# A change to a kernel

A Trainium2 kernel in Tile for eight cores. Each change is traced through the code before it is run; then its result is given, and at the end why.

## The inputs

From the reference program:

~~~python
kernel_name = 'mk_perceiver_d1_seqx_r2_023283'
~~~

The reference program's inputs, by name, type and shape, before any split over the cores:

~~~text
x: bfloat16 [64, 32, 512]
ctx_768: bfloat16 [64, 257, 384]
L0_xattn_Wq: bfloat16 [512, 1024]
L0_xattn_Wk: bfloat16 [384, 1024]
L0_xattn_Wv: bfloat16 [384, 1024]
L0_xattn_Wo: bfloat16 [1024, 512]
L0_xattn_bo: bfloat16 [512]
L0_attn_Wq: bfloat16 [512, 1024]
L0_attn_Wk: bfloat16 [512, 1024]
L0_attn_Wv: bfloat16 [512, 1024]
L0_attn_Wo: bfloat16 [1024, 512]
L0_attn_rel_bias_emb: bfloat16 [32, 16]
L0_ffn_clip_x: bfloat16 [1]
L0_ffn_clip_down: bfloat16 [1]
L0_ffn_w_gate: bfloat16 [1408, 512]
L0_ffn_w_up: bfloat16 [1408, 512]
L0_ffn_w_down: bfloat16 [512, 1408]
~~~

## The kernel

This version passes the check below.

~~~python
import contextlib
import math
import ml_dtypes
import numpy as np
import concourse.tile as tile
from concourse import mybir
from concourse.replica_groups import get_cc_xor_peer_info
BF = mybir.dt.bfloat16
F32 = mybir.dt.float32
AF = mybir.ActivationFunctionType
OP = mybir.AluOpType
AX = mybir.AxisListType
GROUPS = [list(range(8))]
MAGIC = 12582912.0
OFF = 1536.0
F16 = mybir.dt.float16
def input_shard_spec():
    a = ("core_a", "core_b", "hbm")
    return {
        "x": (a, None, None),
        "ctx_768": (a, None, None),
        "L0_ffn_w_gate": (a, None),
        "L0_ffn_w_up": (a, None),
        "L0_ffn_w_down": (a, None),
    }
def _bucket(rp):
    nb = 16
    out = nb if rp > 0 else 0
    n = abs(rp)
    max_exact = nb // 2
    if n < max_exact:
        return out + n
    v = max_exact + int(
        np.float32(np.log(np.float32(n) / np.float32(max_exact)))
        / np.float32(math.log(128 / max_exact))
        * np.float32(nb - max_exact)
    )
    return out + min(v, nb - 1)
def _consts():
    ident = np.eye(128, dtype=np.float32)
    p = np.arange(128)
    bsel = (p[:, None] % 32 == np.arange(32)[None, :]).astype(np.float32)
    m4 = (p[:, None] // 32 == np.arange(4)[None, :]).astype(np.float32)
    mb = (p[:, None] % 4 == np.arange(4)[None, :]).astype(np.float32)
    m16 = ((p[:, None] // 4) % 16 == np.arange(16)[None, :]).astype(np.float32)
    oh = np.zeros((128, 64), np.float32)
    for m in range(63):
        oh[_bucket(31 - m), m] = 1.0
    rep = np.zeros((128, 128), np.float32)
    rep[0:32] = (np.arange(32)[:, None] == np.arange(128)[None, :] % 32)
    return np.concatenate([ident, bsel, m4, mb, m16, oh, rep], axis=1)
def kernel(tc: tile.TileContext, ins: dict, outs: list) -> None:
    nc = tc.nc
    out = outs[0]
    V, S, T, G = nc.vector, nc.scalar, nc.tensor, nc.gpsimd
    cn = _consts()
    cd = nc.inline_tensor(cn.astype(ml_dtypes.bfloat16), name="cpack")
    cf = nc.inline_tensor(np.eye(128, dtype=np.float32), name="cident")
    NCN = cn.shape[1]
    pools = []
    def enter(p):
        v = p.__enter__()
        pools.append(p)
        return v
    W = enter(tc.sbuf_pool(name="w", bufs=1))
    K = enter(tc.sbuf_pool(name="k", bufs=2))
    D = enter(tc.tile_pool(name="d", bufs=1, space=tile.bass.MemoryType.DRAM))
    PP = enter(tc.psum_pool(name="pp", bufs=1))
    BANKS = {"s": 3, "t": 1, "u": 2, "b": 2}
    streams = {"pre": "ub", "w": "ssst", "mid": "b", "A": "b", "A2": "bbt", "B": "susus", "F": "susbsubt"}
    turn = dict.fromkeys(streams, 0)
    def pa(shape, dt=F32, name="pa", st="mid", tag=None):
        if tag is None:
            tag = streams[st][turn[st] % len(streams[st])]
            turn[st] += 1
        return PP.tile(shape, dt, tag=tag, name=name, bufs=BANKS[tag])
    pid = nc.sync.partition_id()
    wz = W.tile([128, 512], BF, name="wz", tag="wz")
    G.memset(wz[:], 0.0)
    def warm(n, w=512, tag=None):
        p = pa([128, 512], name="pwarm", st="pre", tag=tag)
        for _ in range(n):
            T.matmul(out=p[:, 0:w], lhsT=wz[:, 0:128], rhs=wz[:, 0:w], start=True, stop=True)
    S.preload_act_table_set("exp_and_others")
    warm(13)
    early = W.tile([128, 12288], BF, name="early", tag="early")
    wq = early[:, 0:4096].rearrange("p (k c) -> p k c", k=4)
    wk = early[:, 4096:7168].rearrange("p (k c) -> p k c", k=3)
    wkT = early[:, 7168:10240].rearrange("p (j d) -> p j d", j=8)
    qT = early[:, 10240:12288].rearrange("p (j t) -> p j t", j=8)
    x_sb = W.tile([128, 2, 512], BF, name="x_sb")
    nc.sync.dma_start(out=x_sb[:], in_=ins["x"].rearrange("(n b) s d -> (b s) n d", n=2))
    cst = W.tile([128, NCN], BF, name="cst")
    nc.scalar.dma_start(out=cst[:], in_=cd[:, :])
    ident = cst[:, 0:128]
    bsel = cst[:, 128:160]
    m4 = cst[:, 160:164]
    mb = cst[:, 164:168]
    m16 = cst[:, 168:184]
    ohr = cst[:, 184:248]
    rep = cst[:, 248:376]
    def wsrc(key):
        return ins[key].rearrange("(k p) c -> p k c", p=128)
    def wload(key, kchunks, cols, name, tag=None):
        t = W.tile([128, kchunks, cols], BF, name=name, tag=tag or name)
        nc.sync.dma_start(out=t[:], in_=wsrc(key))
        return t
    for i in range(2):
        nc.sync.dma_start(out=wq[:, 2 * i:2 * i + 2, :], in_=wsrc("L0_xattn_Wq")[:, 2 * i:2 * i + 2, :])
    for i in range(3):
        nc.sync.dma_start(out=wk[:, i:i + 1, :], in_=wsrc("L0_xattn_Wk")[:, i:i + 1, :])
    ctx = ins["ctx_768"]
    ctxn = W.tile([128, 8, 2, 384], BF, name="ctxn", tag="ctxn")
    ctxl = W.tile([8, 384], BF, name="ctxl")
    nc.scalar.dma_start(out=ctxl[:], in_=ctx[:, 256, :])
    def ctx_load(b):
        nc.sync.dma_start(out=ctxn[:, b:b + 2], in_=ctx[b:b + 2, 0:256, :].rearrange("b (p k) d -> p b k d", k=2))
    ctx_load(0)
    raw = W.tile([128, 2048], BF, name="raw", tag="raw")
    wr = raw[0:88, :].rearrange("p (n h) -> p n h", n=4)
    wg_r = wr[:, 0:2, :]
    wu_r = wr[:, 2:4, :]
    nc.sync.dma_start(out=wg_r, in_=ins["L0_ffn_w_gate"].rearrange("(n p) h -> p n h", p=88))
    nc.sync.dma_start(out=wu_r, in_=ins["L0_ffn_w_up"].rearrange("(n p) h -> p n h", p=88))
    for b in range(2, 8, 2):
        ctx_load(b)
    wv = wload("L0_xattn_Wv", 3, 1024, "wv")
    wo = wload("L0_xattn_Wo", 8, 512, "wo", tag="wo")
    bo = W.tile([128, 512], BF, name="bo")
    nc.scalar.dma_start(out=bo[:], in_=ins["L0_xattn_bo"][:].partition_broadcast(128))
    identf = W.tile([128, 128], F32, name="identf")
    nc.scalar.dma_start(out=identf[:], in_=cf[:, :])
    clips = W.tile([128, 2], BF, name="clips")
    nc.scalar.dma_start(out=clips[:, 0:1], in_=ins["L0_ffn_clip_x"][:].partition_broadcast(128))
    nc.scalar.dma_start(out=clips[:, 1:2], in_=ins["L0_ffn_clip_down"][:].partition_broadcast(128))
    emb = W.tile([32, 16], BF, name="emb")
    nc.scalar.dma_start(out=emb[:], in_=ins["L0_attn_rel_bias_emb"][:, :])
    aq = wload("L0_attn_Wq", 4, 1024, "aq")
    ak = wload("L0_attn_Wk", 4, 1024, "ak")
    av = wload("L0_attn_Wv", 4, 1024, "av")
    ao = wload("L0_attn_Wo", 8, 512, "ao")
    wd_r = W.tile([64, 1, 1408], BF, name="wd_r", tag="x3")
    nc.sync.dma_start(out=wd_r[:, 0, :], in_=ins["L0_ffn_w_down"][:, :])
    nhalf = W.tile([128, 2], F32, name="nhalf")
    G.memset(nhalf[:], -0.5)
    offs = W.tile([128, 1], F32, name="offs")
    G.memset(offs[:], OFF)
    plm = []
    for tt in range(2):
        t = W.tile([128, 4, 32], BF, name=f"plm{tt}")
        G.memset(t[:], 0.0)
        plm.append(t)
    def ln_stats(xt, nm):
        st = K.tile([128, 6], F32, name="st" + nm, bufs=1)
        mv = K.tile([128, 2], F32, name="mv" + nm, bufs=1)
        ve = K.tile([128, 1], F32, name="ve" + nm, bufs=1)
        rs = K.tile([128, 1], F32, name="rs" + nm, bufs=1)
        V.bn_stats(out=st[:], in_=xt)
        V.bn_aggr(out=mv[:], in_=st[:])
        V.tensor_scalar_add(ve[:], mv[:, 1:2], 1e-5)
        G.tensor_tensor(out=rs[:], in0=ve[:], in1=nhalf[:, 0:1], op=OP.pow)
        return mv[:, 0:1], rs[:]
    def cp(eng, dst, src):
        if eng is S:
            S.copy(out=dst, in_=src)
        else:
            V.tensor_copy(dst, src)
    def transpose_to(dst, src, eng, st, n=4):
        p = pa([128, n, 128], BF, name="ptr", st=st)
        for k in range(n):
            T.transpose(out=p[:, k, :], in_=src[:, k * 128:(k + 1) * 128], identity=ident)
        cp(eng, dst, p[:])
    xnT = W.tile([128, 4, 256], BF, name="xnT", tag="xnT")
    for tt in range(2):
        mu, rs = ln_stats(x_sb[:, tt, :], f"a{tt}")
        xn = K.tile([128, 512], BF, name="xn", tag=f"xn{tt}", bufs=1)
        V.tensor_scalar(out=xn[:], in0=x_sb[:, tt, :], scalar1=mu, scalar2=rs, op0=OP.subtract, op1=OP.mult)
        transpose_to(xnT[:, :, tt * 128:(tt + 1) * 128], xn, (V, S)[tt], "pre")
    xs = {}
    def make_q(half, jq, st):
        ts = slice(half * 128, half * 128 + 128)
        p = pa([128, 4, 128], name="pq", st=st)
        for jj in range(4):
            j = jq * 4 + jj
            for k in range(4):
                xs["q"] = T.matmul(out=p[:, jj, :], lhsT=wq[:, k, j * 128:(j + 1) * 128], rhs=xnT[:, k, ts], start=(k == 0), stop=(k == 3))
        if jq:
            S.mul(out=qT[:, jq * 4:jq * 4 + 4, ts], in_=p[:], mul=0.125)
        else:
            V.tensor_scalar_mul(qT[:, jq * 4:jq * 4 + 4, ts], p[:], 0.125)
    make_q(0, 0, "pre")
    make_q(0, 1, "pre")
    for j2 in range(4):
        p = pa([128, 2, 384], BF, name="pwk", st="w")
        for jj in range(2):
            j = j2 * 2 + jj
            for c in range(3):
                with tc.issue_after(xs["q"].ins):
                    T.transpose(out=p[:, jj, c * 128:(c + 1) * 128], in_=wk[:, c, j * 128:(j + 1) * 128], identity=ident)
        cp(S if j2 % 2 else V, wkT[:, 2 * j2:2 * j2 + 2, :], p[:])
    gT = W.tile([128, 3, 8, 16, 32], BF, name="gT", tag="gT")
    def make_g(qt, cs, st):
        for c in cs:
            pp = [pa([128, 8, 2, 32], name=f"pg{par}", st=st) for par in range(2)]
            last = None
            for j in range(8):
                for par in (1, 0):
                    r = slice(par * 64, par * 64 + 64)
                    with tc.issue_after(last.ins) if last else contextlib.nullcontext():
                        mm = T.matmul(out=pp[par][:, j].rearrange("p b s -> p (b s)"), lhsT=wkT[r, j, c * 128:(c + 1) * 128], rhs=qT[r, j, qt * 64:qt * 64 + 64], start=True, stop=True)
                    if j == 0:
                        last = mm
            for par in range(2):
                dst = gT[:, c, 2 * qt:2 * qt + 2].rearrange("p b (j q) s -> p q j b s", q=2)[:, par]
                cp(S if par or c == 1 else V, dst, pp[par][:])
    ctxT = W.tile([128, 8, 3, 257], BF, name="ctxT", tag="ctxT")
    ctxlR = W.tile([128, 3, 2, 16, 4], BF, name="ctxlR")
    def ctx_last():
        pl = pa([128, 3, 8], BF, name="pctl", tag="t")
        for c in range(3):
            T.transpose(out=pl[:, c, :], in_=ctxl[:, c * 128:(c + 1) * 128], identity=ident[0:8, 0:8])
        V.tensor_copy(ctxT[:, :, :, 256].rearrange("p b c -> p c b"), pl[:])
        ctxlT = W.tile([128, 3, 8], BF, name="ctxlT")
        V.tensor_copy(ctxlT[:], pl[:])
        for c in range(3):
            G.tensor_copy(ctxlR[:, c], ctxlT[:, c].rearrange("p (t b) -> p t b", t=2).unsqueeze(2).to_broadcast((128, 2, 16, 4)))
    def ctx_t(b):
        p = pa([128, 3, 256], BF, name="pct", tag="t" if b < 1 else "b")
        for c in range(3):
            for k in range(2):
                T.transpose(out=p[:, c, k * 128:(k + 1) * 128], in_=ctxn[:, b, k, c * 128:(c + 1) * 128], identity=ident)
        cp(S if b % 2 else V, ctxT[:, b, :, 0:256], p[:])
    plast = [W.tile([128, 4, 4], BF, name=f"plast{tt}") for tt in range(2)]
    def x_scores(u):
        b, g = divmod(u, 4)
        ps = pa([128, 512], name="ps", tag="s")
        for c in range(3):
            T.matmul(out=ps[:, 0:257], lhsT=gT[:, c, b, 4 * g:4 * g + 4, :].rearrange("p h s -> p (h s)"), rhs=ctxT[:, b, c, :], start=(c == 0), stop=(c == 2))
        nm = K.tile([128, 1], F32, name="nm", tag="nm", bufs=4)
        xs["mx"] = V.tensor_reduce(out=nm[:], in_=ps[:, 0:257], axis=AX.X, op=OP.max, negate=True)
        sm = K.tile([128, 1], F32, name="sm", tag="sm", bufs=4)
        P = K.tile([128, 258], BF, name="P", tag="P", bufs=6)
        xs["exp"] = S.activation(out=P[:, 0:257], in_=ps[:, 0:257], func=AF.Exp, bias=nm[:], accum_out=sm[:])
        xs[u] = (P, sm)
    def x_norm(u):
        b, g = divmod(u, 4)
        P, sm = xs[u]
        ri = K.tile([128, 1], F32, name="ri", tag="ri", bufs=4)
        V.reciprocal(ri[:], sm[:])
        G.tensor_scalar(out=P[:, 0:257], in0=P[:, 0:257], scalar1=ri[:], scalar2=1.0, op0=OP.mult, op1=OP.mult)
        xs["norm"] = G.tensor_copy(plast[b // 4][:, g:g + 1, b % 4], P[:, 256:257])
    def x_trans(u):
        b, g = divmod(u, 4)
        P = xs.pop(u)[0]
        if g == 0:
            xs["pt"] = pa([128, 2, 512], BF, name="ppt", tag="t")
        pt = xs["pt"]
        for k in range(2):
            T.transpose(out=pt[:, k, g * 128:(g + 1) * 128], in_=P[:, k * 128:(k + 1) * 128], identity=ident)
        if g == 3:
            ptS = K.tile([128, 2, 512], BF, name="ptS", tag="ptS")
            xs["cp"] = V.tensor_copy(ptS[:], pt[:])
            xs["ptS", b] = ptS
    def x_pv(b, c):
        ptS = xs["ptS", b]
        pu = pa([128, 512], name="pu", tag="u")
        for k in range(2):
            T.matmul(out=pu[:], lhsT=ctxn[:, b, k, c * 128:(c + 1) * 128], rhs=ptS[:, k, :], start=(k == 0), stop=(k == 1))
        cp(V if c == 1 else S, gT[:, c, b], pu[:].rearrange("p (h s) -> p h s", h=16))
    qq = W.tile([128, 2048], BF, name="qq", tag="qq")
    qg = qq[0:88, 0:1024].rearrange("p (n h) -> p n h", n=2)
    qu = qq[0:88, 1024:2048].rearrange("p (n h) -> p n h", n=2)
    scl = {}
    def wquant_steps(src, q, np_, n, f, nm, parts):
        mp = W.tile([np_, n, parts], F32, name="mp" + nm)
        sc = W.tile([np_, n], F32, name="sc" + nm)
        iv = W.tile([np_, n], F32, name="iv" + nm)
        scl[nm] = sc
        w = f // parts
        def peak(i, k):
            V.tensor_reduce(out=mp[:, i, k:k + 1], in_=src[:, i, k * w:(k + 1) * w], axis=AX.X, op=OP.max, apply_absolute_value=True)
        def scales():
            V.tensor_reduce(out=sc[:], in_=mp[:], axis=AX.X, op=OP.max)
            V.tensor_scalar_mul(sc[:], sc[:], 1.0 / 127.0)
            V.reciprocal(iv[:], sc[:])
        def piece(i, f0, fw):
            qf = K.tile([128, 256], F32, name="qf", tag="qf", bufs=3)
            G.tensor_scalar(out=qf[0:np_, 0:fw], in0=src[:, i, f0:f0 + fw], scalar1=iv[:, i:i + 1], scalar2=MAGIC, op0=OP.mult, op1=OP.add)
            G.tensor_scalar(out=q[:, i, f0:f0 + fw], in0=qf[0:np_, 0:fw], scalar1=-MAGIC, scalar2=1.0, op0=OP.add, op1=OP.mult)
        steps = [("mx", lambda i=i, k=k: peak(i, k)) for i in range(n) for k in range(parts)]
        steps.append(("mx", scales))
        steps += [("norm", lambda i=i, f0=f0: piece(i, f0, min(256, f - f0))) for i in range(n) for f0 in range(0, f, 256)]
        return steps
    def pinned(key, f):
        with tc.issue_after(xs[key].ins):
            f()
    mine_gu = W.tile([128, 2, 4, 176], BF, name="mine_gu")
    mine_d = W.tile([128, 11, 64], BF, name="mine_d")
    ms = D.tile([352], F32, name="ms")
    msd = D.tile([64], F32, name="msd")
    alls = D.tile([8, 352], F32, name="alls")
    alld = D.tile([8, 64], F32, name="alld")
    sflat = D.tile([2, 1408], F32, name="sflat")
    def ffn_tr():
        for a, q in ((0, qg), (1, qu)):
            p = pa([128, 4, 176], BF, name="pwg")
            for hc in range(4):
                for n in range(2):
                    T.transpose(out=p[:, hc, n * 88:(n + 1) * 88], in_=q[:, n, hc * 128:(hc + 1) * 128], identity=ident[0:88, 0:88])
            V.tensor_copy(mine_gu[:, a], p[:])
        nc.sync.dma_start(out=ms[0:176].rearrange("(n p) -> p n", p=88), in_=scl["g"][:])
        nc.sync.dma_start(out=ms[176:352].rearrange("(n p) -> p n", p=88), in_=scl["u"][:])
    ffw = {}
    def ffn_gather():
        w_gu = W.tile([128, 2, 4, 8, 176], BF, name="w_gu", tag="early")
        with tc.collective(replica_groups=GROUPS, shared_outs=[w_gu[:], alls[:]], sems=2) as cc:
            s0, s2 = cc.sems
            i2 = cc.remote_dma_broadcast_einops(alls[:].flatten(), ms[:], remote_sem=s2, repeat="R c -> S (R c)")
            i0 = cc.remote_dma_broadcast_einops(w_gu[:], mine_gu[:], remote_sem=s0, repeat="R p a h i -> S p a h R i")
            cc.wait_inc(s2, i2, acquire=[alls[:]])
            cc.wait_inc(s0, i0, acquire=[w_gu[:]])
        for a in range(2):
            nc.sync.dma_start(out=sflat[a].rearrange("(r j) -> r j", r=8), in_=alls[:, a * 176:(a + 1) * 176])
        sgu = W.tile([128, 2, 11], F32, name="sgu")
        for a in range(2):
            nc.sync.dma_start(out=sgu[:, a, :], in_=sflat[a].rearrange("(c p) -> p c", p=128))
        ffw["gu"], ffw["sgu"] = w_gu, sgu
    def ffn_down():
        qd = wd_r
        p = pa([128, 11, 64], BF, name="pwd", st="A")
        for c in range(11):
            T.transpose(out=p[:, c, :], in_=qd[:, 0, c * 128:(c + 1) * 128], identity=ident[0:64, 0:64])
        cp(S, mine_d[:], p[:])
        nc.sync.dma_start(out=msd[:].rearrange("(p n) -> p n", n=1), in_=scl["d"][:])
        w_dn = W.tile([128, 8, 11, 64], BF, name="w_dn")
        with tc.collective(replica_groups=GROUPS, shared_outs=[w_dn[:], alld[:]], sems=2) as cc:
            s1, s2 = cc.sems
            i2 = cc.remote_dma_broadcast_einops(alld[:].flatten(), msd[:], remote_sem=s2, repeat="R c -> S (R c)")
            i1 = cc.remote_dma_broadcast_einops(w_dn[:], mine_d[:], remote_sem=s1, repeat="R p c h -> S p R c h")
            ffw["sent"] = cc.last_trigger
            cc.wait_inc(s2, i2, acquire=[alld[:]])
            cc.wait_inc(s1, i1, acquire=[w_dn[:]])
        sdn = W.tile([128, 512], F32, name="sdn")
        nc.sync.dma_start(out=sdn[:], in_=alld[:].flatten().partition_broadcast(128))
        ffw["dn"], ffw["sdn"] = w_dn, sdn
    vl = W.tile([128, 16, 64], BF, name="vl")
    bias = W.tile([128, 2, 8, 32], BF, name="bias")
    xb = W.tile([128, 2, 512], F32, name="xb", tag="xb")
    x1T = W.tile([128, 4, 256], BF, name="x1T", tag="xnT")
    mxa = W.tile([128, 2], F32, name="mxa")
    def make_vl(n):
        p = pa([128, 4, 64], name="pvl")
        for c in range(3):
            T.matmul(out=p[:].rearrange("p h j -> p (h j)"), lhsT=ctxlR[:, c].rearrange("p t h b -> p (t h b)"), rhs=wv[:, c, n * 256:(n + 1) * 256], start=(c == 0), stop=(c == 2))
        V.tensor_tensor(out=vl[:, n * 4:(n + 1) * 4, :], in0=p[:], in1=m16[:, n * 4:(n + 1) * 4].unsqueeze(2).to_broadcast((128, 4, 64)), op=OP.mult)
    def make_bias():
        pb = pa([32, 32, 16], name="pbias")
        for k in range(32):
            T.matmul(out=pb[:, k, :], lhsT=ohr[0:32, 31 - k:63 - k], rhs=emb[:], start=True, stop=True)
        b32 = W.tile([32, 2, 8, 32], BF, name="b32")
        S.copy(out=b32[:].rearrange("p q j k -> p k j q"), in_=pb[:].rearrange("p k (j q) -> p k j q", q=2))
        pb2 = pa([128, 512], name="pbias2")
        T.matmul(out=pb2[:], lhsT=rep[0:32, :], rhs=b32[:].rearrange("p q j k -> p (q j k)"), start=True, stop=True)
        S.copy(out=bias[:].rearrange("p q j k -> p (q j k)"), in_=pb2[:])
    x2 = xb
    x3 = W.tile([128, 2, 512], F32, name="x3", tag="x3")
    def outproj(tt):
        st = "AB"[tt]
        am = W.tile([128, 4, 4, 4], BF, name=f"am{tt}")
        for g in range(4):
            V.tensor_tensor(out=am[:, g], in0=plast[tt][:, g, :].unsqueeze(1).to_broadcast((128, 4, 4)), in1=m4.unsqueeze(2).to_broadcast((128, 4, 4)), op=OP.mult)
        r = slice(tt * 64, tt * 64 + 64)
        p = pa([128, 4, 32], name="ppl", st=st)
        T.matmul(out=p[r], lhsT=am[:].rearrange("p g h b -> p (g h b)"), rhs=bsel.unsqueeze(1).to_broadcast((128, 4, 32)), start=True, stop=True)
        xs["plm"] = V.tensor_tensor(out=plm[tt][r], in0=p[r], in1=mb[r].unsqueeze(2).to_broadcast((64, 4, 32)), op=OP.mult)
        oT = W.tile([128, 8, 128], BF, name=f"oT{tt}")
        for jq in range(2):
            p = pa([128, 4, 128], name="po", st=st)
            for jj in range(4):
                j = jq * 4 + jj
                T.matmul(out=p[:, jj, :], lhsT=vl[:, 2 * j:2 * j + 2, :].rearrange("p h j -> p (h j)"), rhs=plm[tt][:].rearrange("p b s -> p (b s)"), start=(jj == 0), stop=False, skip_group_check=True)
            for c in range(3):
                for jj in range(4):
                    j = jq * 4 + jj
                    for hh in range(2):
                        h = 2 * j + hh
                        T.matmul(out=p[hh * 64:(hh + 1) * 64, jj, :].rearrange("p (b s) -> p b s", b=4), lhsT=wv[:, c, h * 64:(h + 1) * 64], rhs=gT[:, c, tt * 4:tt * 4 + 4, h, :], start=False, stop=(c == 2), skip_group_check=True)
            cp(S if jq else V, oT[:, jq * 4:jq * 4 + 4, :], p[:])
        x1 = xb[:, tt, :]
        st6 = K.tile([128, 2, 6], F32, name=f"stb{tt}", bufs=1)
        mv = K.tile([128, 2], F32, name=f"mvb{tt}", bufs=1)
        ve = K.tile([128, 1], F32, name=f"veb{tt}", bufs=1)
        rs = K.tile([128, 1], F32, name=f"rsb{tt}", bufs=1)
        for n in range(2):
            cs = slice(n * 256, n * 256 + 256)
            p = pa([128, 256], name="px1", st=st)
            for j in range(8):
                T.matmul(out=p[:], lhsT=oT[:, j, :], rhs=wo[:, j, cs], start=(j == 0), stop=(j == 7))
            V.tensor_tensor(out=x1[:, cs], in0=p[:], in1=x1[:, cs], op=OP.add)
            V.bn_stats(out=st6[:, n, :], in_=x1[:, cs])
        V.bn_aggr(out=mv[:], in_=st6[:].rearrange("p n s -> p (n s)"))
        V.tensor_scalar_add(ve[:], mv[:, 1:2], 1e-5)
        G.tensor_tensor(out=rs[:], in0=ve[:], in1=nhalf[:, 0:1], op=OP.pow)
        xn = K.tile([128, 512], BF, name="xn", tag=f"xn{tt}", bufs=1)
        p = pa([128, 4, 128], BF, name="ptr", st=st)
        for n in range(2):
            cs = slice(n * 256, n * 256 + 256)
            xs["xn", tt] = V.tensor_scalar(out=xn[:, cs], in0=x1[:, cs], scalar1=mv[:, 0:1], scalar2=rs[:], op0=OP.subtract, op1=OP.mult)
            for k in range(2 * n, 2 * n + 2):
                T.transpose(out=p[:, k, :], in_=xn[:, k * 128:(k + 1) * 128], identity=ident)
            cp(V if tt and n else S, x1T[:, 2 * n:2 * n + 2, tt * 128:(tt + 1) * 128], p[:, 2 * n:2 * n + 2])
    sa = {}
    def sa_scores(tt):
        st = ("A", "B")[tt]
        el = V if tt else G
        qkv = W.tile([128, 3, 1024], BF, name=f"qkv{tt}", tag="qq" if tt else "raw")
        q2 = qkv[:, 0, :].rearrange("p (j t) -> p j t", j=8)
        k2 = qkv[:, 1, :].rearrange("p (j t) -> p j t", j=8)
        v2 = qkv[:, 2, :]
        ts = slice(tt * 128, (tt + 1) * 128)
        o2 = W.tile([128, 8, 128], BF, name=f"o2{tt}", tag=f"oT{tt}")
        eTs = {}
        nj = 2 if tt else 4
        nh = 2 * nj
        for ch in range(8 // nj):
            j0 = ch * nj
            js = slice(j0, j0 + nj)
            for dst, w in ((q2, aq), (k2, ak)):
                p = pa([128, nj, 128], name="pqk", st=st)
                for jj in range(nj):
                    for k in range(4):
                        T.matmul(out=p[:, jj, :], lhsT=w[:, k, (j0 + jj) * 128:(j0 + jj + 1) * 128], rhs=x1T[:, k, ts], start=(k == 0), stop=(k == 3))
                S.copy(out=dst[:, js, :], in_=p[:])
            tg = f"{tt}{ch}"
            sb = K.tile([128, nj, 2, 32], F32, name="sb2", tag="sb" + tg, bufs=1)
            nm = K.tile([128, nj, 2], F32, name="nm2", tag="nm2" + tg, bufs=1)
            pss = []
            for par in range(2):
                p = pa([128, nj, 32], name="ps2", st=st)
                pss.append(p)
                r = slice(par * 64, par * 64 + 64)
                T.matmul(out=p[:], lhsT=ident, rhs=bias[:, par, js, :], start=True, stop=False, skip_group_check=True)
                for jj in range(nj):
                    for bb in range(4):
                        t0 = bb * 32
                        T.matmul(out=p[bb * 32:(bb + 1) * 32, jj, :], lhsT=q2[r, j0 + jj, t0:t0 + 32], rhs=k2[r, j0 + jj, t0:t0 + 32], start=False, stop=True, tile_position=(par * 64, bb * 32), skip_group_check=True)
                V.tensor_reduce(out=nm[:, :, par], in_=p[:], axis=AX.X, op=OP.max, negate=True)
            sbv = sb[:].rearrange("p j q k -> p (j q) k")
            for par in range(2):
                V.tensor_tensor(out=sb[:, :, par, :], in0=pss[par][:], in1=nm[:, :, par].unsqueeze(2).to_broadcast((128, nj, 32)), op=OP.add)
            e = K.tile([128, nh, 32], BF, name="e2", tag="e" + tg, bufs=1)
            xs["exp", tt] = S.activation(out=e[:], in_=sbv, func=AF.Exp)
            sm = K.tile([128, nh], F32, name="sm2", tag="sm2" + tg, bufs=1)
            V.tensor_reduce(out=sm[:], in_=e[:], axis=AX.X, op=OP.add)
            ri = K.tile([128, nh], F32, name="ri2", tag="ri2" + tg, bufs=1)
            V.reciprocal(ri[:], sm[:])
            el.tensor_tensor(out=e[:], in0=e[:], in1=ri[:].unsqueeze(2).to_broadcast((128, nh, 32)), op=OP.mult)
            eT = K.tile([128, nh, 32], BF, name="eT", tag="eT" + tg, bufs=1)
            V.transpose(out=eT[:].rearrange("p h k -> p (h k)"), in_=e[:].rearrange("p h k -> p (h k)"))
            for i in range(nh):
                eTs[2 * j0 + i] = eT[:, i, :]
        sa[tt] = (v2, o2, eTs)
    def sa_v(tt, ns=(0, 1)):
        st = ("A2", "B")[tt]
        v2, o2, eTs = sa[tt]
        ts = slice(tt * 128, (tt + 1) * 128)
        for n in ns:
            p = pa([128, 512], name="pv", st=st)
            for k in range(4):
                T.matmul(out=p[:], lhsT=x1T[:, k, ts], rhs=av[:, k, n * 512:(n + 1) * 512], start=(k == 0), stop=(k == 3))
            for i in range(2):
                S.copy(out=v2[:, n * 512 + i * 256:n * 512 + i * 256 + 256], in_=p[:, i * 256:(i + 1) * 256])
    def sa_out(tt, hf):
        st = ("A2", "B")[tt]
        v2, o2, eTs = sa[tt]
        for bb in range(4):
            r = slice(bb * 32, bb * 32 + 32)
            p = pa([128, 4, 32], name="po2", st=st)
            for hh in range(8):
                h = hf * 8 + hh
                T.matmul(out=p[(h % 2) * 64:(h % 2) * 64 + 64, hh // 2, :], lhsT=v2[r, h * 64:(h + 1) * 64], rhs=eTs[h][r], start=True, stop=True, tile_position=(bb * 32, (h % 2) * 64))
            dst = o2[:, hf * 4:hf * 4 + 4, bb * 32:bb * 32 + 32]
            if tt and hf and bb % 2 == 0:
                V.tensor_copy(dst, p[:])
            else:
                xs["o2", tt] = S.copy(out=dst, in_=p[:])
    px2 = {}
    def out2(tt, jh):
        o2 = sa[tt][1]
        if jh == 0:
            px2[tt] = [pa([128, 256], name="px2", tag="b" if tt or n == 0 else "t") for n in range(2)]
        for n in range(2):
            for j in range(jh * 4, jh * 4 + 4):
                xs["px2"] = T.matmul(out=px2[tt][n][:], lhsT=o2[:, j, :], rhs=ao[:, j, n * 256:n * 256 + 256], start=(j == 0), stop=(j == 7))
    def post2(tt):
        st = K.tile([128, 2, 6], F32, name=f"stc{tt}", bufs=1)
        mv = K.tile([128, 2], F32, name=f"mvc{tt}", bufs=1)
        ve = K.tile([128, 1], F32, name=f"vec{tt}", bufs=1)
        rs_ = K.tile([128, 1], F32, name=f"rsc{tt}", bufs=1)
        for n in range(2):
            cs, p = slice(n * 256, n * 256 + 256), px2[tt][n]
            with tc.issue_after(xs["xn", 1].ins):
                V.tensor_tensor(out=x2[:, tt, cs], in0=p[:], in1=x2[:, tt, cs], op=OP.add)
            V.bn_stats(out=st[:, n, :], in_=x2[:, tt, cs])
        V.bn_aggr(out=mv[:], in_=st[:].rearrange("p n s -> p (n s)"))
        V.tensor_scalar_add(ve[:], mv[:, 1:2], 1e-5)
        with tc.issue_after(ffw["sent"].ins):
            G.tensor_tensor(out=rs_[:], in0=ve[:], in1=nhalf[:, 0:1], op=OP.pow)
        mu, rs = mv[:, 0:1], rs_[:]
        V.tensor_scalar(out=x3[:, tt, :], in0=x2[:, tt, :], scalar1=mu, scalar2=None, op0=OP.subtract)
        mc = K.tile([128, 1], F32, name=f"mc{tt}", bufs=1)
        V.tensor_reduce(out=mc[:], in_=x3[:, tt, :], axis=AX.X, op=OP.max, apply_absolute_value=True)
        if tt == 0:
            V.tensor_tensor(out=mxa[:, 0:1], in0=mc[:], in1=rs, op=OP.mult)
        else:
            V.scalar_tensor_tensor(out=mxa[:, 1:2], in0=mc[:], scalar=rs, in1=mxa[:, 0:1], op0=OP.mult, op1=OP.max)
        S.activation(out=x3[:, tt, :], in_=x3[:, tt, :], func=AF.Copy, scale=rs)
    ctx_t(0)
    ctx_last()
    make_g(0, (0, 1, 2), "pre")
    sg = W.tile([128, 2], F32, name="sg")
    sgrow = W.tile([1, 2, 128], F32, name="sgrow")
    def make_sg():
        with tc.issue_after(xs["exp"].ins), tc.issue_after(xs["cp"].ins):
            S.activation(out=sg[:], in_=clips[:], func=AF.Tanh, scale=0.5)
            V.tensor_scalar(out=sg[:], in0=sg[:], scalar1=1.0, scalar2=0.5 / 127.0, op0=OP.add, op1=OP.mult)
            V.tensor_copy(sgrow[:], sg[0:1, :].unsqueeze(2).to_broadcast((1, 2, 128)))
    def make_xb():
        for tt in range(2):
            G.tensor_tensor(out=xb[:, tt, :], in0=x_sb[:, tt, :], in1=bo[:], op=OP.add)
    extra = {
        0: [lambda: ctx_t(1)], 3: [lambda: ctx_t(2)], 5: [lambda: ctx_t(3)],
        9: [lambda: ctx_t(4)], 13: [lambda: ctx_t(5)],
        16: [ffn_tr, ffn_gather], 17: [lambda: ctx_t(6)], 21: [lambda: ctx_t(7)],
        20: [make_bias], 22: [make_xb], 24: [lambda: outproj(0)], 26: [make_sg], 28: [lambda: sa_scores(0)],
    }
    for qt, u0 in ((1, 2), (2, 9), (3, 17)):
        for c in range(3):
            extra.setdefault(u0 + c, []).append(lambda qt=qt, c=c: make_g(qt, (c,), "mid"))
    for jq in range(2):
        extra.setdefault(5 + 2 * jq, []).append(lambda jq=jq: make_q(1, jq, "mid"))
    for n in range(4):
        extra.setdefault((14, 15, 18, 19)[n], []).append(lambda n=n: pinned("mx", lambda: make_vl(n)))
    gs = wquant_steps(wg_r, qg, 88, 2, 512, "g", 1)
    us = wquant_steps(wu_r, qu, 88, 2, 512, "u", 1)
    ds = wquant_steps(wd_r[:], wd_r, 64, 1, 1408, "d", 4)
    for steps, u0 in ((gs, 2), (us, 8), (ds, 15)):
        for i, f in enumerate(steps):
            extra.setdefault(u0 + i, []).insert(0, lambda f=f: pinned(*f))
    extra.setdefault(26, []).append(ffn_down)
    for u in range(32 + 8):
        if u < 32:
            x_scores(u)
        if 0 <= u - 1 < 32:
            x_norm(u - 1)
        if 0 <= u - 3 < 32:
            x_trans(u - 3)
        if u >= 7 and (u - 7) % 4 < 3 and (u - 7) // 4 < 8:
            x_pv((u - 7) // 4, (u - 7) % 4)
        for f in extra.get(u, ()):
            f()
    outproj(1)
    sa_scores(1)
    sa_v(0)
    for hf in range(2):
        sa_out(0, hf)
    sa_v(1)
    sa_out(1, 0)
    for hf in range(2):
        out2(0, hf)
    post2(0)
    out2(1, 0)
    sa_out(1, 1)
    out2(1, 1)
    post2(1)
    with tc.issue_after(xs["exp", 1].ins), tc.issue_after(xs["o2", 1].ins):
        S.preload_act_table(AF.Silu)
    w_gu, w_dn, sgu, sdn = ffw["gu"], ffw["dn"], ffw["sgu"], ffw["sdn"]
    def global_scale(mx, idx):
        m1 = mx
        if idx:
            m1 = W.tile([128, 1], F32, name="m1")
            V.tensor_reduce(out=m1[:], in_=mx, axis=AX.X, op=OP.max)
            m1 = m1[:]
        pt = pa([1, 128], name="pmt", st="F")
        tr = T.transpose(out=pt[:], in_=m1, identity=identf[:])
        with tc.issue_after(tr.ins):
            if idx == 0:
                px3_t(1)
            warm(6 if idx else 3, 384)
        m3 = W.tile([1, 1], F32, name=f"m3{idx}")
        V.tensor_reduce(out=m3[:], in_=pt[:], axis=AX.X, op=OP.max)
        allm = W.tile([1, 8, 1], F32, name=f"allm{idx}")
        with tc.collective(replica_groups=GROUPS, shared_outs=[allm[:]], sems=1) as cc:
            (sx,) = cc.sems
            inc = cc.remote_dma_broadcast_einops(allm[:], m3[:], remote_sem=sx, repeat="R p f -> S p R f")
            cc.wait_inc(sx, inc, acquire=[allm[:]])
        pb_ = pa([128, 8], name="pmb", st="F")
        mm = T.matmul(out=pb_[:], lhsT=sgrow[:, idx, :], rhs=allm[:].rearrange("p r f -> p (r f)"), start=True, stop=True)
        with tc.issue_after(mm.ins):
            warm(4, 256) if idx else warm(6, 384)
        sc = W.tile([128, 1], F32, name=f"gsc{idx}")
        V.tensor_reduce(out=sc[:], in_=pb_[:], axis=AX.X, op=OP.max)
        iv = W.tile([128, 1], F32, name=f"giv{idx}")
        V.reciprocal(iv[:], sc[:])
        return sc, iv
    x3T = W.tile([128, 4, 256], F32, name="x3T", tag="raw")
    def px3_t(tt):
        px3 = pa([128, 4, 128], name="px3", tag="s")
        for c in range(4):
            T.transpose(out=px3[:, c, :], in_=x3[:, tt, c * 128:(c + 1) * 128], identity=identf[:])
        S.copy(out=x3T[:, :, tt * 128:(tt + 1) * 128], in_=px3[:])
    with tc.issue_after(xs["px2"].ins):
        warm(8, 512)
    px3_t(0)
    sx, ix = global_scale(mxa[:, 1:2], 0)
    xqT = W.tile([128, 4, 256], BF, name="xqT", tag="xnT")
    def clamp(o, t):
        V.tensor_scalar(out=t, in0=t, scalar1=OFF + 127.0, scalar2=OFF - 128.0, op0=OP.min, op1=OP.max)
        return V.tensor_scalar(out=o, in0=t, scalar1=-OFF, scalar2=None, op0=OP.add)
    xqh = K.tile([128, 4, 256], F16, name="xqh", tag="xqh", bufs=1)
    for c in (1, 2):
        S.activation(out=xqh[:, c, :], in_=x3T[:, c, :], func=AF.Identity, scale=ix[:], bias=offs[:])
    for c in (0, 3):
        V.tensor_scalar(out=xqh[:, c, :], in0=x3T[:, c, :], scalar1=ix[:], scalar2=OFF, op0=OP.mult, op1=OP.add)
        last = clamp(xqT[:, c, :], xqh[:, c, :])
        if c == 0:
            for c in (1, 2):
                clamp(xqT[:, c, :], xqh[:, c, :])
    gc = W.tile([128, 2, 11], F32, name="gc")
    with tc.issue_after(last.ins):
        V.tensor_scalar(out=gc[:], in0=sgu[:], scalar1=sx[:], scalar2=None, op0=OP.mult)
    hT = W.tile([128, 11, 256], F32, name="hT", tag="ctxT")
    mxh = W.tile([128, 11], F32, name="mxh")
    wf = w_gu[:].rearrange("p a h r i -> p a h (r i)")
    for c in range(11):
        p = [pa([128, 256], name=f"pgu{a}", st="F") for a in range(2)]
        for a in range(2):
            for k in range(4):
                T.matmul(out=p[a][:], lhsT=wf[:, a, k, c * 128:(c + 1) * 128], rhs=xqT[:, k, :], start=(k == 0), stop=(k == 3))
        th = K.tile([128, 256], F32, name="th", tag="f1", bufs=5)
        S.activation(out=th[:], in_=p[0][:], func=AF.Silu, scale=gc[:, 0, c:c + 1])
        V.scalar_tensor_tensor(out=hT[:, c, :], in0=p[1][:], scalar=gc[:, 1, c:c + 1], in1=th[:], op0=OP.mult, op1=OP.mult)
        V.tensor_reduce(out=mxh[:, c:c + 1], in_=hT[:, c, :], axis=AX.X, op=OP.max, apply_absolute_value=True)
    warm(3, 384)
    sh, ih = global_scale(mxh[:], 1)
    hq = W.tile([128, 11, 256], BF, name="hq", tag="wo")
    hh = W.tile([128, 11, 256], F16, name="hh", tag="ctxn")
    def scaled(eng, tt, c0, n):
        ts = slice(tt * 128, tt * 128 + 128)
        h, o = hT[:, c0:c0 + n, ts], hh[:, c0:c0 + n, ts]
        if eng is S:
            S.activation(out=o, in_=h, func=AF.Identity, scale=ih[:], bias=offs[:])
        else:
            eng.tensor_scalar(out=o, in0=h, scalar1=ih[:], scalar2=OFF, op0=OP.mult, op1=OP.add)
    def clamped(tt, c0, n, eng=V):
        ts = slice(tt * 128, tt * 128 + 128)
        t, o = hh[:, c0:c0 + n, ts], hq[:, c0:c0 + n, ts]
        if eng is V:
            return clamp(o, t)
        G.tensor_scalar(out=t, in0=t, scalar1=OFF + 127.0, scalar2=OFF - 128.0, op0=OP.min, op1=OP.max)
        G.tensor_scalar(out=o, in0=t, scalar1=-OFF, scalar2=1.0, op0=OP.add, op1=OP.mult)
    scaled(S, 0, 2, 4)
    scaled(G, 0, 9, 2)
    scaled(V, 0, 0, 2)
    clamped(0, 0, 2)
    clamped(0, 2, 4)
    scaled(V, 0, 6, 3)
    done = clamped(0, 6, 3)
    clamped(0, 9, 2, G)
    scaled(S, 1, 0, 6)
    with tc.issue_after(done.ins):
        clamped(1, 0, 6)
        scaled(V, 1, 6, 5)
        clamped(1, 6, 5)
    every = W.tile([128, 2, 2, 8, 256], BF, name="every", tag="gT")
    NPC = 4
    ev = every[:]
    with tc.collective(replica_groups=GROUPS, shared_outs=[every[:]], sems=NPC + 1) as cc:
        for i in range(NPC):
            tt, n = divmod(i, 2)
            cs = slice(n * 256, (n + 1) * 256)
            p = pa([128, 256], name="py", tag="s")
            for c in range(11):
                T.matmul(out=p[:].rearrange("p (r h) -> p r h", r=4), lhsT=hq[:, c, tt * 128:(tt + 1) * 128], rhs=w_dn[:, n * 4:(n + 1) * 4, c, :], start=(c == 0), stop=(c == 10))
            t1 = K.tile([128, 256], F32, name="y1", tag="f1", bufs=5)
            V.scalar_tensor_tensor(out=t1[:], in0=p[:], scalar=sh[:], in1=sdn[:, cs], op0=OP.mult, op1=OP.mult)
            V.tensor_tensor(out=ev[:, tt, n, 0, :], in0=t1[:], in1=x2[:, tt, cs], op=OP.add)
        for arm in tc.SwitchCoreId([mybir.EngineType.Pool], n=256):
            rank = arm.logical % 8
            first = arm.logical - rank
            peers = {r: get_cc_xor_peer_info(first + r, r, node_id_4=arm.node_id_4) for r in range(1, 8)}
            if rank:
                to = peers[rank]
                for i in range(NPC):
                    tt, n = divmod(i, 2)
                    cc.remote_dma(ev[:, tt, n, rank, :], ev[:, tt, n, 0, :], remote_sem=cc.sems[i], local_sem=cc.sems[NPC], pid=to.peer_pid, routing_id=to.peer_routing_id, dma_engine_mask=to.peer_dma_mask)
                cc.wait_inc(cc.sems[NPC], NPC * to.peer_dma_mask.bit_count(), acquire_for_writing=[ev[:, :, :, 0, :]], block_collective=True)
            else:
                cc.wait_entry_barrier(synchronizes=[ev[:, :, :, 7, :]])
                for i in range(NPC):
                    tt, n = divmod(i, 2)
                    cc.wait_inc(cc.sems[i], sum(p.peer_dma_mask.bit_count() for p in peers.values()), acquire=[ev[:, tt, n, 1:8]])
    dst = out.rearrange("(r t b) s (n c) -> (b s) t n r c", r=8, t=2, n=2)
    for i in range(NPC):
        tt, n = divmod(i, 2)
        with tc.If(pid == 0):
            nc.sync.dma_start(out=dst[:, tt, n], in_=ev[:, tt, n])
    for p_ in reversed(pools):
        p_.__exit__(None, None, None)
~~~

## The check

Each version is built for the chip and then run in the instruction-level simulator with its race detector on. The run must end, and the outputs must be finite and agree with the reference within bounds. A version can fail by a data race, a semaphore race, a deadlock, NaN or inf, wrong values, a read of memory that it has not written, or a refusal by the build. The simulator fills memory that was never written with NaN and refuses most reads of bytes that still belong to an earlier tile. Tile gives a tile its slot at its first write; tiles of one tag take their slots in the order in which the code first writes them, while other ready work may be reordered; a deadlock over slots is found when the kernel is built. The race detector takes semaphore waits and drains, with what follows from them, as order. Queue order serves between TensorE's matmuls and transposes, except in the row-tile case below; on another engine it does not order a compute instruction's write after an earlier compute instruction's read, whatever the distance. It also counts as data races, when nothing orders them, two engines on one PSUM bank and 32-partition quadrant, reads included; two matmuls from different row tiles of one tiling mode into one bank and quadrant; and two Pool instructions in which different Q7 cores both read or both write the same 16 partitions, the cores being counted from each operand's start partition. A wait on an engine's compute instruction covers its earlier compute instructions. Most reads of SBUF or PSUM bytes last written under another tensor's name are refused, padding included.

## Change 1, to the kernel above

~~~diff
--- before.py
+++ after.py
@@ -488,7 +488,7 @@
     def out2(tt, jh):
         o2 = sa[tt][1]
         if jh == 0:
-            px2[tt] = [pa([128, 256], name="px2", tag="b" if tt or n == 0 else "t") for n in range(2)]
+            px2[tt] = [pa([128, 256], name="px2", tag=("tu", "bb")[tt][n]) for n in range(2)]
         for n in range(2):
             for j in range(jh * 4, jh * 4 + 4):
                 xs["px2"] = T.matmul(out=px2[tt][n][:], lhsT=o2[:, j, :], rhs=ao[:, j, n * 256:n * 256 + 256], start=(j == 0), stop=(j == 7))
@@ -531,8 +531,8 @@
     extra = {
         0: [lambda: ctx_t(1)], 3: [lambda: ctx_t(2)], 5: [lambda: ctx_t(3)],
         9: [lambda: ctx_t(4)], 13: [lambda: ctx_t(5)],
-        16: [ffn_tr, ffn_gather], 17: [lambda: ctx_t(6)], 21: [lambda: ctx_t(7)],
-        20: [make_bias], 22: [make_xb], 24: [lambda: outproj(0)], 26: [make_sg], 28: [lambda: sa_scores(0)],
+        16: [ffn_tr, ffn_gather], 17: [lambda: ctx_t(6)], 20: [lambda: ctx_t(7)],
+        20: [make_bias], 21: [make_xb], 22: [lambda: outproj(0)], 27: [make_sg], 25: [lambda: sa_scores(0)], 31: [lambda: sa_v(0)],
     }
     for qt, u0 in ((1, 2), (2, 9), (3, 17)):
         for c in range(3):
@@ -561,16 +561,15 @@
             f()
     outproj(1)
     sa_scores(1)
-    sa_v(0)
     for hf in range(2):
         sa_out(0, hf)
     sa_v(1)
     sa_out(1, 0)
+    out2(1, 0)
+    sa_out(1, 1)
     for hf in range(2):
         out2(0, hf)
     post2(0)
-    out2(1, 0)
-    sa_out(1, 1)
     out2(1, 1)
     post2(1)
     with tc.issue_after(xs["exp", 1].ins), tc.issue_after(xs["o2", 1].ins):
~~~

### Trace

1. Diff in order.
   - `px2` tags become `("tu", "bb")[tt][n]`: tt=0 takes t and u in place of t and b; tt=1 keeps b, b.
   - `extra`: `ctx_t(7)` moves from key 21 to key 20, `make_xb` 22→21, `outproj(0)` 24→22, `make_sg` 26→27, `sa_scores(0)` 28→25; `sa_v(0)` is new at 31.
   - The tail drops `sa_v(0)` and puts `out2(1, 0)` and `sa_out(1, 1)` before `out2(0, hf)` and `post2(0)`.

2. `px2` tags. BANKS give t 1 slot, u 2, b 2. `px2[1]` fills both b slots from `out2(1, 0)` until `post2(1)` reads them. Does anything between need b? `sa_out(1, 1)` draws from B = "susus", only s and u. `out2(0, hf)` draws t and u. `post2` draws none. The next possible b is `warm(8, 512)` on "pre", after `post2(1)`. No cycle arises there. The t slot last served `sa_out(0, 1)`, whose copy frees it; each u tile of `sa_out(1, 1)` is freed by its own copy to `o2`.

3. Operands in the new tail order. `out2(1, 0)` reads `o2[:, j]` for j=0..3; `sa_out(1, 0)` wrote `o2[:, 0:4]` for all four `bb`. `out2(1, 1)` reads j=4..7, written by `sa_out(1, 1)`. Each accumulation opens with `start=(j == 0)` in its own bank and closes at j=7, with other groups elsewhere. `xs["px2"]` still ends at `out2(1, 1)`. These hold.

4. `outproj(0)` at u=22: are its inputs complete? `plast[0]` needs `x_norm(0..15)`, the last at u=16. `gT[:, c, 0:4]` needs `x_pv(3, c)`, issued at u=19, 20, 21. `make_vl` runs at 14, 15, 18, 19. `xb` is written at u=21 by `make_xb`. All come before u=22 in code order, so Tile sees the dependences.

5. `sa_scores(0)` at u=25: `x1T` comes from u=22 and `bias` from `make_bias` at u=20. `qkv0` takes tag raw; the last raw reader is the u-weight quantisation, seven steps from u=8, ending at u=14. `sa_v(0)` at u=31 finds `sa[0]` set at 25 and draws b, b from A2; each tile is emptied by two `S.copy`. `ffn_down` at 26 follows the d steps, eleven from u=15, ending at u=25. `make_sg` at 27 finds `xs["exp"]` and `xs["cp"]` set.

6. `ctx_t(7)` at key 20. The literal now reads `20: [lambda: ctx_t(7)],` and, on the next line, `20: [make_bias]`. Does a Python dict literal join equal keys? It does not: the later value replaces the earlier, so `extra[20]` is `[make_bias]`. Later additions use `setdefault(...).append` or `.insert(0, ...)`; at 20 only a pinned d step is put in front. None restores `ctx_t(7)`. Calls left: `ctx_t(0)` before the loop, 1 at u=0, 2 at 3, 3 at 5, 4 at 9, 5 at 13, 6 at 17. There is no call for 7.

7. Who else writes `ctxT[:, 7, :, 0:256]`? `ctx_last` writes only `ctxT[:, :, :, 256]`, one column per b and c. `cp(S if b % 2 else V, ctxT[:, b, :, 0:256], p[:])` is the sole writer of the other columns. `hT` shares tag ctxT but is written long after. So 3 × 256 columns of b=7 stay unwritten.

8. Who reads them? At u=28, divmod(28, 4) = (7, 0): `x_scores(28)` runs a matmul with `rhs=ctxT[:, b, c, :]`, b=7, all 257 columns, c=0..2; u=29..31 do the same. At u=27, b=6 is filled, so u=28 is the first bad trip. The read is unconditional on every core. The tile is the first under its tag, so the bytes hold the simulator's NaN fill; unstopped, NaN would pass through Exp, `P`, `plast[1]` and `x_pv(7, c)`.

9. Weighing. Slots and orderings elsewhere close, and no build-time cycle was found. The certain fault is the read of never-written `ctxT` columns at u=28, on every schedule. It is forecast to be met as an uninitialised read; its consequence, if only values are examined, would be NaN, the close alternative.

Verdict before the run: it reads memory that it has not written, or goes out of bounds (chance of passing: 2 in 100).

### Result

The version read memory that it had not written, or went out of bounds.

~~~text
concourse.bass_interp.WorkerFailure: Worker process crashed during simulation: 2 (exit code 1), 3 (exit code 1), 4 (exit code 1), 5 (exit code 1), 6 (exit code 1), 7 (exit code 1)
Worker 2 raised RuntimeError: Attempt to read data for sbuf tensor ctxT_277 (id: 40) accessed memory that's partially uninitialized
(The other workers' errors are in this exception's `raised`, and on stderr.)
~~~

## Trying a fix

Step 6 found this fault: the second key 20 discards `ctx_t(7)`. The message's partially uninitialized `ctxT_277` is tile `ctxT`, whose columns for b=7 lack 0:256 (step 7) and are read from `x_scores(28)` onward (step 8). One list at key 20 must hold both calls.

~~~diff
--- before.py
+++ after.py
@@ -532,6 +532,6 @@
         0: [lambda: ctx_t(1)], 3: [lambda: ctx_t(2)], 5: [lambda: ctx_t(3)],
         9: [lambda: ctx_t(4)], 13: [lambda: ctx_t(5)],
-        16: [ffn_tr, ffn_gather], 17: [lambda: ctx_t(6)], 20: [lambda: ctx_t(7)],
-        20: [make_bias], 21: [make_xb], 22: [lambda: outproj(0)], 27: [make_sg], 25: [lambda: sa_scores(0)], 31: [lambda: sa_v(0)],
+        16: [ffn_tr, ffn_gather], 17: [lambda: ctx_t(6)], 20: [lambda: ctx_t(7), make_bias],
+        21: [make_xb], 22: [lambda: outproj(0)], 27: [make_sg], 25: [lambda: sa_scores(0)], 31: [lambda: sa_v(0)],
     }
     for qt, u0 in ((1, 2), (2, 9), (3, 17)):
~~~

`ctx_t(7)` now fills the 768 missing columns at u=20, eight trips before their first read. Its one `b` tile is emptied by its own copy before `make_bias` needs more, so two slots suffice; SBUF use is unchanged. No other key is repeated. The remaining risk is a fault in the later phases that the early stop hid, such as the new `px2` order; its slots appear to close without a cycle. Chance of passing: 90 in 100.

The patched version passed the check.

The run confirms that the merged list at key 20 cures the fault and that nothing it had hidden fails the check; the patched version was not run on a chip. `ctx_t(7)` now executes, with no order added beyond its own dependences, and no part of the change or overlap is given up. Key 21, where the call stood before the change, would also put the write before its first read, in one list with `make_xb`.

## Why change 1 failed

The deciding rule is Python's: of equal keys in a dict literal the later value stays, and the `setdefault(...)` loops only add to the list that survived. Before the change `ctx_t(7)` had key 21 to itself in the literal and `make_bias` had key 20, so both ran. On a chip nothing would load those columns either, and the scores of batch 7 would be computed from leftover bytes (not run).

The trace in hindsight. The forecast was right. Step 6 decided it; steps 7 and 8 found the sole writer and the first bad trip. Recounted: seven g and seven u steps (two peaks, one scales, four pieces) end at u=8 and u=14; eleven d steps (four, one, six) end at u=25. The result settles step 9's doubt between a refused read and NaN: the read was refused. The patched version keeps the new `px2` tags, the tail order and `ctx_t(7)` at key 20, so the closings of steps 2, 3 and 5 agree with its pass, though that shows nothing about the chip.

To carry over. When a change renumbers the keys of a schedule written as a dict literal, look for a key that now appears twice, and list for each tile slice the call that still writes it before its first read.
